# Pool-side waits before the indirect scatters and gathers of expert rows, in the shared-expert phase and the last phase

A Trainium2 kernel in raw Bass, reviewed for correctness before it was run.

## The reference

~~~python
import numpy as np
import jax
import jax.numpy as jnp
def _softmax(x, axis=-1):
    return jax.nn.softmax(x, axis=axis)
def _gelu(x):
    return jax.nn.gelu(x, approximate=True)
def _silu(x):
    return jax.nn.silu(x)
def _sigmoid(x):
    return jax.nn.sigmoid(x)
def _layernorm(x, axis=-1, eps=1e-05):
    m = jnp.mean(x, axis=axis, keepdims=True)
    v = jnp.var(x, axis=axis, keepdims=True)
    return (x - m) / jnp.sqrt(v + eps)
def _scatter_add(tgt, idx, src, axis=0):
    return tgt.at[idx].add(src)
def _segment_sum(src, seg, n):
    return jax.ops.segment_sum(src, seg, n)
kernel_name = 'mk_adj_ffn_d2_adj_r2_90f83a'
def setup_inputs(seed: int=0):
    np.random.seed(seed)
    _w = jnp.asarray
    def _rec_inputs():
        import jax
        import jax.numpy as jnp
        _gk = jax.random.key(seed)
        x = -0.0002928 + 1 * jax.random.normal(jax.random.fold_in(_gk, 1), (64, 128, 128), jnp.float32)
        _a = jax.random.bernoulli(jax.random.fold_in(_gk, 2), 0.03125, (64, 128, 128))
        adj = _a.astype(jnp.int32)
        return (x, adj)
    x, adj = _rec_inputs()
    def _L0_gnn_setup():
        import jax, jax.numpy as jnp
        import numpy as np
        NEG_BIG = -9000000000000000.0
        key = jax.random.key(seed)
        k1, k2, k3, k4 = jax.random.split(key, 4)
        B, N, F_in, F_out = (4, 2048, 128, 128)
        h = jax.random.normal(k1, (B, N, F_in), dtype=jnp.float32)
        adj = jax.random.randint(k2, (B, N, N), 0, 2, dtype=jnp.int32)
        bW = 1.414 * np.sqrt(6.0 / (F_in + F_out))
        W = jax.random.uniform(k3, (F_in, F_out), minval=-bW, maxval=bW, dtype=jnp.float32)
        ba = 1.414 * np.sqrt(6.0 / (2 * F_out + 1))
        a = jax.random.uniform(k4, (2 * F_out, 1), minval=-ba, maxval=ba, dtype=jnp.float32)
        return {'h': h, 'adj': adj, 'W': W, 'a': a}
    _L0_gnn_all = _L0_gnn_setup()
    _L0_gnn_in = {k: v for k, v in _L0_gnn_all.items() if k in ('W', 'a')}
    del _L0_gnn_all
    def _L0_ffn_setup():
        import jax, jax.numpy as jnp
        import numpy as np
        B, S, D, F, E, K = (8, 1024, 128, 512, 8, 2)
        key = jax.random.key(seed)
        ks = jax.random.split(key, 10)
        s = 0.02
        return {'x': jax.random.normal(ks[0], (B, S, D), dtype=jnp.float32), 'Wr': jax.random.normal(ks[1], (D, E), dtype=jnp.float32) * s, 'W1s': jax.random.normal(ks[2], (D, F), dtype=jnp.float32) * s, 'b1s': jnp.zeros((F,), dtype=jnp.float32), 'W2s': jax.random.normal(ks[3], (F, D), dtype=jnp.float32) * s, 'b2s': jnp.zeros((D,), dtype=jnp.float32), 'W1p': jax.random.normal(ks[4], (E, D, F), dtype=jnp.float32) * s, 'b1p': jnp.zeros((E, F), dtype=jnp.float32), 'W2p': jax.random.normal(ks[5], (E, F, D), dtype=jnp.float32) * s, 'b2p': jnp.zeros((E, D), dtype=jnp.float32)}
    _L0_ffn_all = _L0_ffn_setup()
    _L0_ffn_in = {k: v for k, v in _L0_ffn_all.items() if k in ('Wr', 'W1s', 'b1s', 'W2s', 'b2s', 'W1p', 'b1p', 'W2p', 'b2p')}
    del _L0_ffn_all
    def _L1_gnn_setup():
        import jax, jax.numpy as jnp
        import numpy as np
        ALPHA = 0.2
        NEG_PAD = jnp.float32(-2.0 ** 31)
        def _gru_cell(inp, h, w_ih, w_hh, b_ih, b_hh):
            H = h.shape[-1]
            gi = inp @ w_ih.T + b_ih
            gh = h @ w_hh.T + b_hh
            i_r, i_z, i_n = (gi[:, :H], gi[:, H:2 * H], gi[:, 2 * H:])
            h_r, h_z, h_n = (gh[:, :H], gh[:, H:2 * H], gh[:, 2 * H:])
            r = jax.nn.sigmoid(i_r + h_r)
            z = jax.nn.sigmoid(i_z + h_z)
            n = jnp.tanh(i_n + r * h_n)
            return (1.0 - z) * n + z * h
        key = jax.random.key(seed)
        ks = jax.random.split(key, 8)
        B, N, D = (8, 1024, 128)
        H = 128
        return {'adj_mask': jax.random.randint(ks[0], (B, N, N), 0, 2, dtype=jnp.int32), 'x': jax.random.normal(ks[1], (B, N, D), dtype=jnp.float32), 'W': jax.random.normal(ks[2], (D, H), dtype=jnp.float32) * (1.0 / np.sqrt(D)), 'a': jax.random.normal(ks[3], (2 * H, 1), dtype=jnp.float32) * 0.05, 'w_ih': jax.random.normal(ks[4], (3 * H, D), dtype=jnp.float32) * (1.0 / np.sqrt(D)), 'w_hh': jax.random.normal(ks[5], (3 * H, H), dtype=jnp.float32) * (1.0 / np.sqrt(H)), 'b_ih': jnp.zeros((3 * H,), dtype=jnp.float32), 'b_hh': jnp.zeros((3 * H,), dtype=jnp.float32)}
    _L1_gnn_all = _L1_gnn_setup()
    _L1_gnn_in = {k: v for k, v in _L1_gnn_all.items() if k in ('W', 'a', 'w_ih', 'w_hh', 'b_ih', 'b_hh')}
    del _L1_gnn_all
    def _L1_ffn_setup():
        import jax, jax.numpy as jnp
        import numpy as np
        B, K, D = (256, 16, 128)
        E = 32
        H = int(D * 0.25)
        key = jax.random.key(seed)
        ks = jax.random.split(key, 7)
        d_rs = D ** (-0.5)
        h_rs = H ** (-0.5)
        x = jax.random.normal(ks[0], (B, K, D), dtype=jnp.float32)
        router_w = jax.random.uniform(ks[1], (E, D), jnp.float32, -d_rs, d_rs)
        router_b = jax.random.uniform(ks[2], (E,), jnp.float32, -d_rs, d_rs)
        W1 = jax.random.uniform(ks[3], (E, D, H), jnp.float32, -h_rs, h_rs)
        b1 = jax.random.uniform(ks[4], (E, H), jnp.float32, -h_rs, h_rs)
        W2 = jax.random.uniform(ks[5], (E, H, D), jnp.float32, -d_rs, d_rs)
        b2 = jax.random.uniform(ks[6], (E, D), jnp.float32, -d_rs, d_rs)
        return {'x': x, 'router_w': router_w, 'router_b': router_b, 'W1': W1, 'b1': b1, 'W2': W2, 'b2': b2}
    _L1_ffn_all = _L1_ffn_setup()
    _L1_ffn_in = {k: v for k, v in _L1_ffn_all.items() if k in ('router_w', 'router_b', 'W1', 'b1', 'W2', 'b2')}
    del _L1_ffn_all
    return {'x': x, 'adj': adj, 'L0_gnn_W': _L0_gnn_in['W'], 'L0_gnn_a': _L0_gnn_in['a'], 'L0_ffn_Wr': _L0_ffn_in['Wr'], 'L0_ffn_W1s': _L0_ffn_in['W1s'], 'L0_ffn_b1s': _L0_ffn_in['b1s'], 'L0_ffn_W2s': _L0_ffn_in['W2s'], 'L0_ffn_b2s': _L0_ffn_in['b2s'], 'L0_ffn_W1p': _L0_ffn_in['W1p'], 'L0_ffn_b1p': _L0_ffn_in['b1p'], 'L0_ffn_W2p': _L0_ffn_in['W2p'], 'L0_ffn_b2p': _L0_ffn_in['b2p'], 'L1_gnn_W': _L1_gnn_in['W'], 'L1_gnn_a': _L1_gnn_in['a'], 'L1_gnn_w_ih': _L1_gnn_in['w_ih'], 'L1_gnn_w_hh': _L1_gnn_in['w_hh'], 'L1_gnn_b_ih': _L1_gnn_in['b_ih'], 'L1_gnn_b_hh': _L1_gnn_in['b_hh'], 'L1_ffn_router_w': _L1_ffn_in['router_w'], 'L1_ffn_router_b': _L1_ffn_in['router_b'], 'L1_ffn_W1': _L1_ffn_in['W1'], 'L1_ffn_b1': _L1_ffn_in['b1'], 'L1_ffn_W2': _L1_ffn_in['W2'], 'L1_ffn_b2': _L1_ffn_in['b2']}
def reference(x, adj, L0_gnn_W, L0_gnn_a, L0_ffn_Wr, L0_ffn_W1s, L0_ffn_b1s, L0_ffn_W2s, L0_ffn_b2s, L0_ffn_W1p, L0_ffn_b1p, L0_ffn_W2p, L0_ffn_b2p, L1_gnn_W, L1_gnn_a, L1_gnn_w_ih, L1_gnn_w_hh, L1_gnn_b_ih, L1_gnn_b_hh, L1_ffn_router_w, L1_ffn_router_b, L1_ffn_W1, L1_ffn_b1, L1_ffn_W2, L1_ffn_b2):
    import jax
    import jax.numpy as jnp
    def _L0_gnn_ref(h, adj, W, a):
        import jax, jax.numpy as jnp
        import numpy as np
        NEG_BIG = -9000000000000000.0
        F_out = W.shape[1]
        Wh = jnp.einsum('bnf,fo->bno', h, W)
        src = Wh @ a[:F_out, 0]
        dst = Wh @ a[F_out:, 0]
        e = jax.nn.leaky_relu(src[:, :, None] + dst[:, None, :], negative_slope=0.2)
        scores = jnp.where(adj > 0, e, jnp.float32(NEG_BIG))
        attention = jax.nn.softmax(scores, axis=2)
        h_prime = jnp.einsum('bij,bjo->bio', attention, Wh)
        return jax.nn.relu(h_prime)
    def _L0_ffn_ref(x, Wr, W1s, b1s, W2s, b2s, W1p, b1p, W2p, b2p):
        import jax, jax.numpy as jnp
        import numpy as np
        B, S, D, F, E, K = (8, 1024, 128, 512, 8, 2)
        gelu = lambda t: jax.nn.gelu(t, approximate=False)
        shared = gelu(x @ W1s + b1s) @ W2s + b2s
        rw = jax.nn.softmax(x @ Wr, axis=-1)
        topw, topi = jax.lax.top_k(rw, K)
        topw = topw / jnp.sum(topw, axis=-1, keepdims=True)
        mask = jnp.sum(jax.nn.one_hot(topi, E, dtype=topw.dtype) * topw[..., None], axis=-2)
        h = gelu(jnp.einsum('bsd,edf->bsef', x, W1p) + b1p)
        priv = jnp.einsum('bsef,efd->bsed', h, W2p) + b2p
        routed = jnp.einsum('bsed,bse->bsd', priv, mask)
        return shared + routed
    def _L1_gnn_ref(adj_mask, x, W, a, w_ih, w_hh, b_ih, b_hh):
        import jax, jax.numpy as jnp
        import numpy as np
        ALPHA = 0.2
        NEG_PAD = jnp.float32(-2.0 ** 31)
        def _gru_cell(inp, h, w_ih, w_hh, b_ih, b_hh):
            H = h.shape[-1]
            gi = inp @ w_ih.T + b_ih
            gh = h @ w_hh.T + b_hh
            i_r, i_z, i_n = (gi[:, :H], gi[:, H:2 * H], gi[:, 2 * H:])
            h_r, h_z, h_n = (gh[:, :H], gh[:, H:2 * H], gh[:, 2 * H:])
            r = jax.nn.sigmoid(i_r + h_r)
            z = jax.nn.sigmoid(i_z + h_z)
            n = jnp.tanh(i_n + r * h_n)
            return (1.0 - z) * n + z * h
        B, N, D = x.shape
        H = W.shape[1]
        Wh = jnp.einsum('bnd,dh->bnh', x, W)
        Wh1 = Wh @ a[:H, :]
        Wh2 = Wh @ a[H:, :]
        e = jax.nn.leaky_relu(Wh1 + jnp.swapaxes(Wh2, 1, 2), negative_slope=ALPHA)
        scores = jnp.where(adj_mask > 0, e, NEG_PAD)
        attention = jax.nn.softmax(scores, axis=2)
        graph_out = jnp.einsum('bnm,bmh->bnh', attention, Wh)
        out = _gru_cell(graph_out.reshape(-1, H), x.reshape(-1, H), w_ih, w_hh, b_ih, b_hh)
        return out.reshape(B, N, H)
    def _L1_ffn_ref(x, router_w, router_b, W1, b1, W2, b2):
        import jax, jax.numpy as jnp
        import numpy as np
        B, K, D = (256, 16, 128)
        E = 32
        H = int(D * 0.25)
        xf = x.reshape(-1, D)
        logits = xf @ router_w.T + router_b
        idx = jnp.argmax(logits, axis=-1)
        w1t = jnp.take(W1, idx, axis=0)
        h = jnp.einsum('nd,ndh->nh', xf, w1t) + jnp.take(b1, idx, axis=0)
        h = jax.nn.relu(h)
        w2t = jnp.take(W2, idx, axis=0)
        out = jnp.einsum('nh,nhd->nd', h, w2t) + jnp.take(b2, idx, axis=0)
        out = jax.nn.relu(out)
        return out.reshape(x.shape)
    x = x + _L0_gnn_ref(_layernorm(x, axis=-1), adj, L0_gnn_W, L0_gnn_a)
    x = x + _L0_ffn_ref(_layernorm(x, axis=-1), L0_ffn_Wr, L0_ffn_W1s, L0_ffn_b1s, L0_ffn_W2s, L0_ffn_b2s, L0_ffn_W1p, L0_ffn_b1p, L0_ffn_W2p, L0_ffn_b2p)
    x = x + _L1_gnn_ref(adj, _layernorm(x, axis=-1), L1_gnn_W, L1_gnn_a, L1_gnn_w_ih, L1_gnn_w_hh, L1_gnn_b_ih, L1_gnn_b_hh)
    x = x + _L1_ffn_ref(_layernorm(x, axis=-1), L1_ffn_router_w, L1_ffn_router_b, L1_ffn_W1, L1_ffn_b1, L1_ffn_W2, L1_ffn_b2)
    return x
_drawn_inputs = setup_inputs
def setup_inputs(seed=0):
    import zlib
    import numpy as np
    out = dict(_drawn_inputs(seed))
    spreads = {'L0_ffn_b1s': (0.0, 0.302),
     'L0_ffn_b2s': (0.0, 0.1),
     'L0_ffn_b1p': (0.0, 0.405),
     'L0_ffn_b2p': (0.0, 0.1),
     'L1_gnn_b_ih': (0.0, 0.1),
     'L1_gnn_b_hh': (0.0, 0.35)}
    factors = {'L1_ffn_b1': 7.204, 'L1_ffn_b2': 2.877}
    for name, (base, spread) in spreads.items():
        noise = np.random.default_rng([zlib.crc32(name.encode()), seed]).standard_normal(out[name].shape)
        drawn = base * np.exp(spread * noise) if base else spread * noise
        out[name] = jnp.asarray(drawn.astype(out[name].dtype))
    for name, factor in factors.items():
        out[name] = (out[name] * factor).astype(out[name].dtype)
    return out
~~~

## The kernel before

This version passed the check below.

Parts that the change does not touch are left out, as marked.

~~~python
from contextlib import ExitStack, contextmanager
import concourse.bass as bass
from concourse import mybir
P = 128
B = 64
GT = 4
G = B // GT
TOK = GT * P
U = 2
E0, F0, K0 = 8, 512, 2
FC = F0 // P
NP = B * P * K0 // P + E0
UT = 4
E1, H1 = 32, 32
EC = P // H1
C1 = E1 // EC
EPS = 1e-5
SLOPE = 0.2
BIG = 2.0 ** 60
F32 = mybir.dt.float32
F32R = mybir.dt.float32r
BF16 = mybir.dt.bfloat16
I32 = mybir.dt.int32
U32 = mybir.dt.uint32
ALU = mybir.AluOpType
ACT = mybir.ActivationFunctionType
AXX = mybir.AxisListType.X
# ... lines 28 to 34 left out
def phase_semaphores(nc, prefix):
    with ExitStack() as ctx:
        made = []
        def sem(name):
            made.append(ctx.enter_context(nc.semaphore(prefix + name)))
            return made[-1]
        yield sem
        with nc.Block() as block:
            @block.gpsimd
            def _(pool):
                for s in made:
# ... lines 46 to 102 left out
def setup(nc, ctx, K, W):
    with phase_semaphores(nc, "setup_") as sem, ExitStack() as tmp:
        def sb(name, shape, dt=F32):
            return tmp.enter_context(nc.sbuf_tensor(name, shape, dt))
# ... lines 107 to 112 left out
        ps = tmp.enter_context(nc.psum_tensor("setup_ps", [P, 2, 512], F32))
        ps2 = tmp.enter_context(nc.psum_tensor("setup_ps2", [P, 512], F32))
# ... lines 115 to 122 left out
        def _(sp):
            for dst, src in loads:
                sp.dma_start(dst, src).then_inc(loaded, 16)
        @block.gpsimd
        def _(pool):
            nc.gpsimd.memset(K.ident[:], 0.0).then_inc(zeroed, 1)
            nc.gpsimd.memset(K.nhalf[:], -0.5)
            nc.gpsimd.iota(K.iota_i[:], [[1, E1]], base=0, channel_multiplier=0).then_inc(iota_made, 1)
            pool.wait_ge(zeroed, 1)
            nc.gpsimd.affine_select(out=K.ident[:], in_=K.ident[:], compare_op=ALU.not_equal, fill=1.0, base=0,
                                    pattern=[[-1, P]], channel_multiplier=1).then_inc(ident_made, 1)
        @block.tensor
# ... lines 135 to 159 left out
class Constants:
    def __init__(self, ctx, nc):
        def sb(name, shape, dt=F32):
            return ctx.enter_context(nc.sbuf_tensor(name, shape, dt))
# ... lines 164 to 171 left out
def phase_a(nc, K, X, XNT, R, x, adj):
    with phase_semaphores(nc, "a_") as sem, ExitStack() as ctx:
        def sb(name, shape, dt=F32):
            return [ctx.enter_context(nc.sbuf_tensor(f"a_{name}{u}", shape, dt)) for u in range(U)]
        def bank(name):
            return [ctx.enter_context(nc.psum_tensor(f"a_{name}{u}", [P, 512], F32)) for u in range(U)]
# ... lines 178 to 180 left out
        T = Tiles(sb, E0, K0)
# ... lines 182 to 189 left out
        S = stages(sem, """
# ... lines 191 to 200 left out
        with nc.Block() as start:
            @start.gpsimd
            def _(pool):
                for s in S.values():
# ... lines 205 to 209 left out
        def _(sp):
# ... lines 211 to 227 left out
            for u in both:
                sp.wait_ge(rows_out[u], 16 * (G // U) + 16)
        @block.gpsimd
        def _(pool):
            with pool.Fori(0, G // U) as i:
                for u in both:
                    ready(pool, S["var"], i, u)
                    nc.gpsimd.tensor_tensor(T.rstd[u][:], T.var[u][:], K.nhalf[:], ALU.pow).then_inc(S["rstd"], 1)
                for u in both:
                    ready(pool, S["x1"], i, u)
                    nc.gpsimd.tensor_copy(X[:, bass.ds((U * i + u) * GT, GT), :], x1[u][:]).then_inc(S["x_kept"], 1)
                for u in both:
                    ready(pool, S["var1"], i, u)
                    nc.gpsimd.tensor_tensor(T.rstd[u][:], T.var[u][:], K.nhalf[:], ALU.pow).then_inc(S["rstd1"], 1)
                for u in both:
                    ready(pool, S["xnt1"], i, u)
                    nc.gpsimd.tensor_copy(XNT[:, bass.ds((U * i + u) * TOK, TOK)], xnt[u][:]).then_inc(S["kept"], 1)
        @block.vector
        def _(dve):
# ... lines 247 to 381 left out
class Routing:
    def __init__(self, ctx, nc):
        def sb(name, shape, dt=F32):
            return ctx.enter_context(nc.sbuf_tensor(name, shape, dt))
# ... lines 386 to 389 left out
        self.cleared = ctx.enter_context(nc.semaphore("rows_cleared"))
        self.rows = nc.dram_tensor("rows", (P, B, P), F32, kind="Internal").ap()
        self.sorted = nc.dram_tensor("sorted_rows", (NP * P, P), F32, kind="Internal").ap()
        self.routed = nc.dram_tensor("routed_rows", (NP * P, P), F32, kind="Internal").ap()
def clear_rows(nc, R):
    with nc.sbuf_tensor("no_rows", [P, NP * P // 4], F32) as zeros, phase_semaphores(nc, "clear_") as sem:
# ... lines 396 to 406 left out
def sort_picks(nc, K, R):
    with phase_semaphores(nc, "s_") as sem, ExitStack() as ctx:
        def sb(name, shape, dt=F32):
            return ctx.enter_context(nc.sbuf_tensor("s_" + name, shape, dt))
# ... lines 411 to 419 left out
        ps_rank = ctx.enter_context(nc.psum_tensor("s_ps_rank", [P, B, E0], F32))
        ps_count = ctx.enter_context(nc.psum_tensor("s_ps_count", [P, B, E0], F32))
        zeroed, masks_made, tile_made, hots_made, counted, step = (sem(n) for n in ("zeroed", "masks_made", "tile_made", "hots_made", "counted", "step"))
        block = ctx.enter_context(nc.Block())
        @block.gpsimd
        def _(pool):
            nc.gpsimd.iota(tile_i[:], [[1, NP]], base=0, channel_multiplier=0).then_inc(tile_made, 1)
            nc.gpsimd.memset(earlier_f[:], 1.0).then_inc(zeroed, 1)
            pool.wait_ge(zeroed, 1)
            nc.gpsimd.affine_select(out=earlier_f[:], in_=earlier_f[:], compare_op=ALU.is_gt, fill=0.0, base=0,
                                    pattern=[[1, P]], channel_multiplier=-1).then_inc(masks_made, 1)
        @block.tensor
# ... lines 432 to 461 left out
            nc.vector.tensor_copy(tiles[:], tiles_i[:])
            then(nc.vector.tensor_copy(ends[0][:], tiles_i[:]))
            end = running(ends, 0, E0)
            nc.vector.tensor_tensor(past[:], tile_f[:].unsqueeze(2).to_broadcast([1, NP, E0]),
                                    end[0:1].unsqueeze(1).to_broadcast([1, NP, E0]), ALU.is_ge)
            nc.vector.tensor_tensor(before[:], upto[:], count[:], ALU.subtract)
            then(nc.vector.tensor_tensor(first[:], end[:], tiles[:], ALU.subtract))
            nc.vector.tensor_reduce(expert_f[:], past[:], AXX, ALU.add)
            then(nc.vector.scalar_tensor_tensor(before[:], first[:].unsqueeze(1).to_broadcast([P, B, E0]), float(P), before[:],
                                                ALU.mult, ALU.add))
            nc.vector.tensor_scalar(R.expert[:], expert_f[:], float(E0 - 1), None, ALU.min)
            then(nc.vector.tensor_tensor(row[:], before[:], ps_rank[:], ALU.add))
            for k in range(K0):
                then(nc.vector.tensor_tensor(own[:], row[:], R.hot[k][:], ALU.mult))
                then(nc.vector.tensor_reduce(slot_f[:, :, k], own[:], AXX, ALU.add))
            nc.vector.tensor_copy(R.slot[:], slot_f[:])
class Experts:
    def __init__(self, ctx, nc):
        self.b = ctx.enter_context(nc.sbuf_tensor("e_b", [2, E0 * (F0 + P)], F32R))
        self.b1 = self.b[:, 0:E0 * F0].rearrange("o (e f) -> o e f", e=E0)
        self.b2 = self.b[:, E0 * F0:].rearrange("o (e f) -> o e f", e=E0)
        self.ones = ctx.enter_context(nc.sbuf_tensor("e_ones", [2, P], F32R))
    def hold_weights(self, ctx, nc):
        self.w = [ctx.enter_context(nc.sbuf_tensor(f"e_w_{h}", [P, 2 * E0, F0], F32R)) for h in "hl"]
def split_biases(nc, E, W):
    with phase_semaphores(nc, "eb_") as sem, ExitStack() as ctx:
        raw = ctx.enter_context(nc.sbuf_tensor("eb_raw", [2, E0 * (F0 + P)], F32))
        low = ctx.enter_context(nc.sbuf_tensor("eb_low", [2, E0 * (F0 + P)], F32R))
        ones = ctx.enter_context(nc.sbuf_tensor("eb_ones", [2, P], F32))
        loaded, high_made, low_made, moved, ones_made = (sem(n) for n in ("loaded", "high_made", "low_made", "moved", "ones_made"))
        block = ctx.enter_context(nc.Block())
        @block.sync
        def _(sp):
            for r in range(2):
                sp.dma_start(raw[r:r + 1, 0:E0 * F0], W["L0_ffn_b1p"]).then_inc(loaded, 16)
                sp.dma_start(raw[r:r + 1, E0 * F0:], W["L0_ffn_b2p"]).then_inc(loaded, 16)
        @block.gpsimd
        def _(pool):
            pool.wait_ge(low_made, 1)
            pool.dma_start(E.b[1:2], low[1:2]).then_inc(moved, 16)
            pool.wait_ge(moved, 16)
        @block.vector
        def _(dve):
            nc.vector.memset(ones[:], 1.0).then_inc(ones_made, 1)
            dve.wait_ge(ones_made, 1)
            nc.vector.tensor_copy(E.ones[:], ones[:])
            dve.wait_ge(loaded, 64)
            nc.vector.tensor_copy(E.b[:], raw[:]).then_inc(high_made, 1)
            dve.wait_ge(high_made, 1)
            nc.vector.tensor_tensor(low[:], raw[:], E.b[:].bitcast(F32), ALU.subtract).then_inc(low_made, 1)
def shared_expert(nc, K, X, XNT, R, E, W):
    with phase_semaphores(nc, "b_") as sem, ExitStack() as ctx:
        def sb(name, shape, dt=F32):
            return ctx.enter_context(nc.sbuf_tensor("b_" + name, shape, dt))
        w1_raw, w2_raw = sb("w1_raw", [P, F0]), sb("w2_raw", [P, FC, P])
        w1, w2 = [sb(f"w1_{h}", [P, F0], F32R) for h in "hl"], [sb(f"w2_{h}", [P, FC, P], F32R) for h in "hl"]
        b1, b2 = sb("b1", [P, FC]), sb("b2", [P, 1])
        raw = [sb(f"raw{k}", [P, F0]) for k in range(2)]
        rows = [sb(f"rows{k}", [P, GT, P]) for k in range(2)]
        slots = [sb(f"slots{k}", [P, GT * K0]) for k in range(2)]
        xs = [sb(f"x_{h}", [P, TOK], F32R) for h in "hl"]
        hidden = [sb(f"hidden{k}", [P, TOK]) for k in range(2)]
        hs = [[sb(f"hs{k}{h}", [P, TOK], F32R) for h in "hl"] for k in range(2)]
        total = sb("total", [P, TOK])
        def bank(name, n):
            return [ctx.enter_context(nc.psum_tensor(f"b_{name}{k}", [P, 512], F32)) for k in range(n)]
        ps_h, ps_y, ps_t = bank("ps_h", 3), bank("ps_y", 1)[0], bank("ps_t", 1)[0]
        PASSES = ((0, 0), (0, 1), (1, 0))
        w_loaded, w_high = sem("w_loaded"), sem("w_high")
        with ExitStack() as tmp:
            start = tmp.enter_context(nc.Block())
            @start.sync
            def _(sp):
                sp.dma_start(w1_raw[:], W["L0_ffn_W1s"]).then_inc(w_loaded, 16)
                sp.dma_start(w2_raw[:], W["L0_ffn_W2s"].rearrange("(c f) d -> f c d", c=FC)).then_inc(w_loaded, 16)
                sp.dma_start(b1[:], W["L0_ffn_b1s"]).then_inc(w_loaded, 16)
                sp.dma_start(b2[:], W["L0_ffn_b2s"]).then_inc(w_loaded, 16)
                sp.wait_ge(w_loaded, 64)
            @start.vector
            def _(dve):
                dve.wait_ge(w_loaded, 64)
                nc.vector.tensor_copy(w1[0][:], w1_raw[:])
                nc.vector.tensor_copy(w2[0][:], w2_raw[:]).then_inc(w_high, 1)
                dve.wait_ge(w_high, 1)
                nc.vector.tensor_tensor(w1[1][:], w1_raw[:], w1[0][:].bitcast(F32), ALU.subtract)
                nc.vector.tensor_tensor(w2[1][:], w2_raw[:], w2[0][:].bitcast(F32), ALU.subtract)
            @start.gpsimd
            def _(pool):
                pool.wait_ge(R.cleared, 64)
        x_high, x_low, h_ps, h_act, h_high, h_low, h_used = (sem(n) for n in ("x_high", "x_low", "h_ps", "h_act", "h_high", "h_low", "h_used"))
        y_out, out_ps, x_done = sem("y_out"), sem("out_ps"), sem("x_done")
        raw_in, rows_in, slots_in, scattered = ([sem(f"{n}{k}") for k in range(2)] for n in ("raw_in", "rows_in", "slots_in", "scattered"))
        raw_high, raw_low = sem("raw_high"), sem("raw_low")
        SCATTERS = 16 * GT * K0
        with nc.Block() as credits:
            @credits.gpsimd
            def _(pool):
                for s, n in ((h_ps, 1), (h_act, 3), (h_low, 2), (h_used, 2), (y_out, 1), (out_ps, 1), (x_done, 1)):
                    pool.sem_inc(s, n)
        block = ctx.enter_context(nc.Block())
        @block.sync
        def _(sp):
            def load(g, k):
                sp.dma_start(rows[k][:], R.rows[:, bass.ds(g * GT, GT), :]).then_inc(rows_in[k], 16)
                sp.dma_start(slots[k][:], R.slot[:, bass.ds(g * GT, GT), :].bitcast(F32).rearrange("p t k -> p (t k)")).then_inc(slots_in[k], 16)
                sp.dma_start(raw[k][:], W["L0_ffn_Wp"][:, bass.ds(g, 1), :].rearrange("p o f -> p (o f)")).then_inc(raw_in[k], 16)
            for k in range(2):
                load(k, k)
            with sp.Fori(1, G // 2) as i:
                for k in range(2):
                    sp.wait_ge(scattered[k], SCATTERS * i)
                    sp.wait_ge(raw_low, 2 * i + (k - 1))
                    load(2 * i + k, k)
            for k in range(2):
                sp.wait_ge(scattered[k], SCATTERS * (G // 2))
        @block.gpsimd
        def _(pool):
            with pool.Fori(0, G // 2) as i:
                for k in range(2):
                    pool.wait_ge(rows_in[k], 16 * i + 16)
                    pool.wait_ge(slots_in[k], 16 * i + 16)
                    for t in range(GT):
                        for j in range(K0):
                            n = K0 * t + j
                            pool.indirect_dma_start(R.sorted, bass.IndirectOffsetOnAxis(ap=slots[k][:, n:n + 1].bitcast(U32), axis=0),
                                                    rows[k][:, t, :], None).then_inc(scattered[k], 16)
        @block.tensor
        def _(pe):
            with pe.Fori(0, G) as g:
                def up(c):
                    if c == 0:
                        pe.wait_ge(x_low, g + 1)
                    pe.wait_ge(h_act, FC * g + (c + 1))
                    for n, (a, b) in enumerate(PASSES):
                        last = nc.tensor.matmul(ps_h[c % 3][:], w1[a][:, c * P:(c + 1) * P], xs[b][:], start=(n == 0), stop=(n == 2))
                    last.then_inc(h_ps, 1)
                def down(c):
                    if c == 0:
                        pe.wait_ge(y_out, g + 1)
                    pe.wait_ge(h_low, FC * g + (c + 3))
                    for n, (a, b) in enumerate(PASSES):
                        last = nc.tensor.matmul(ps_y[:], w2[a][:, c, :], hs[c % 2][b][:], start=(c == 0 and n == 0),
                                                stop=(c == FC - 1 and n == 2))
                    last.then_inc(h_used, 1)
                for c in range(FC + 2):
                    if c < FC:
                        up(c)
                    if c >= 2:
                        down(c - 2)
                pe.wait_ge(y_out, g + 2)
                pe.wait_ge(x_done, g + 1)
                for t in range(GT):
                    last = nc.tensor.transpose(ps_t[:, t * P:(t + 1) * P], total[:, t * P:(t + 1) * P], K.ident[:])
                last.then_inc(out_ps, 1)
        @block.scalar
        def _(act):
            with act.Fori(0, G // 2) as i:
                for k in range(2):
                    g = 2 * i + k
                    act.wait_ge(h_ps, FC * g + 1)
                    nc.scalar.copy(xs[0][:], XNT[:, bass.ds(g * TOK, TOK)]).then_inc(x_high, 1)
                    for c in range(FC):
                        act.wait_ge(h_ps, FC * g + (c + 2))
                        act.wait_ge(h_low, FC * g + (c + 1))
                        nc.scalar.activation(hidden[c % 2][:], ps_h[c % 3][:], ACT.Gelu, bias=b1[:, c:c + 1]).then_inc(h_act, 1)
                    act.wait_ge(h_used, FC * g + (FC + 2))
                    act.wait_ge(out_ps, g + 1)
                    nc.scalar.activation(total[:], ps_y[:], ACT.Identity, bias=b2[:]).then_inc(y_out, 1)
                    act.wait_ge(raw_in[k], 16 * i + 16)
                    nc.scalar.copy(E.w[0][:, bass.ds(g, 1), :].rearrange("p o f -> p (o f)"), raw[k][:]).then_inc(raw_high, 1)
        @block.vector
        def _(dve):
            with dve.Fori(0, G // 2) as i:
                for k in range(2):
                    g = 2 * i + k
                    dve.wait_ge(x_high, g + 1)
                    nc.vector.tensor_tensor(xs[1][:], XNT[:, bass.ds(g * TOK, TOK)], xs[0][:].bitcast(F32), ALU.subtract).then_inc(x_low, 1)
                    for c in range(FC):
                        dve.wait_ge(h_act, FC * g + (c + 4))
                        dve.wait_ge(h_used, FC * g + (c + 1))
                        nc.vector.tensor_copy(hs[c % 2][0][:], hidden[c % 2][:]).then_inc(h_high, 1)
                        dve.wait_ge(h_high, FC * g + (c + 1))
                        nc.vector.tensor_tensor(hs[c % 2][1][:], hidden[c % 2][:], hs[c % 2][0][:].bitcast(F32),
                                                ALU.subtract).then_inc(h_low, 1)
                    dve.wait_ge(raw_high, g + 1)
                    high = E.w[0][:, bass.ds(g, 1), :].rearrange("p o f -> p (o f)").bitcast(F32)
# ... lines 648 to 652 left out
def routed_experts(nc, K, R, E):
    with phase_semaphores(nc, "r_") as sem, ExitStack() as ctx:
        def sb(name, shape, dt=F32, n=2):
            return [ctx.enter_context(nc.sbuf_tensor(f"r_{name}{k}", shape, dt)) for k in range(n)]
        def bank(name, n=2):
            return [ctx.enter_context(nc.psum_tensor(f"r_{name}{k}", [P, 512], F32)) for k in range(n)]
# ... lines 659 to 667 left out
        NI = NP // UT
# ... lines 669 to 762 left out
                    for stage, ahead in ((round_rows, 1), (gelu, 0), (round_hidden, -1)):
                        a, b = tile_before(i, j + ahead)
                        if exists(a, b):
                            stage(a, b)
            round_rows(0, 0)
            body(0)
            with act.Fori(1, NI - 1) as i:
                body(i)
            body(NI - 1)
            round_hidden(NI - 1, UT - 1)
        @block.vector
        def _(dve):
            def rest_rows(i, j):
                after(dve, x_high, i, j)
                nc.vector.tensor_tensor(x_l[j % 2][:], ps_x[j % 2][:, 0:P], x_h[j % 2][:].bitcast(F32), ALU.subtract).then_inc(x_low, 1)
            def rest_hidden(i, j):
                after(dve, h_high, i, j)
                nc.vector.tensor_tensor(h_l[j % 2][:], ps_t[j % 2][:], h_h[j % 2][:].bitcast(F32), ALU.subtract).then_inc(h_low, 1)
            def take(i, j):
                after(dve, y_ps, i, j)
                if not isinstance(i, int) or i > 0:
                    dve.wait_ge(y_stored[j], 16 * i)
                nc.vector.tensor_copy(y[j][:], ps_y[j % 2][:, 0:P]).then_inc(y_sb, 1)
            def body(i):
                for j in range(UT):
                    for stage, ahead in ((rest_rows, 1), (rest_hidden, -1), (take, -2)):
                        a, b = tile_before(i, j + ahead)
                        if exists(a, b):
                            stage(a, b)
            rest_rows(0, 0)
            body(0)
            with dve.Fori(1, NI - 1) as i:
                body(i)
            body(NI - 1)
            rest_hidden(NI - 1, UT - 1)
            take(NI - 1, UT - 2)
            take(NI - 1, UT - 1)
def phase_c(nc, K, X, R, W, adj, out):
    with phase_semaphores(nc, "c_") as sem, ExitStack() as ctx:
        def one(name, shape, dt=F32):
            return ctx.enter_context(nc.sbuf_tensor("c_" + name, shape, dt))
        def sb(name, shape, dt=F32):
            return [one(f"{name}{u}", shape, dt) for u in range(U)]
        def bank(name):
            return [ctx.enter_context(nc.psum_tensor(f"c_{name}{u}", [P, 512], F32)) for u in range(U)]
        w_ih, w_hh, w_r1 = one("w_ih", [P, 3, P]), one("w_hh", [P, 3, P]), one("w_r1", [P, E1])
        b_ih, b_hh, b_gate = one("b_ih", [P, 3]), one("b_hh", [P, 3]), one("b_gate", [P, 2])
        b_r1 = one("b_r1", [P, E1])
        w1, b1 = one("w1", [P, C1, P]), one("b1", [P, C1])
        w2, b2 = one("w2", [P, C1, P]), one("b2", [E1, P])
        shut = one("shut", [E1, C1, P], BF16)
        T = Tiles(sb, E1, 1)
        adj_sb, closed = sb("adj", [P, GT, P], I32), sb("closed", [P, TOK], BF16)
        x2, x3, x4 = sb("x2", [P, GT, P]), sb("x3", [P, GT, P]), sb("x4", [P, GT, P])
        xnt, wh, scaled, score = sb("xnt", [P, TOK]), sb("wh", [P, GT, P]), sb("scaled", [P, TOK]), sb("score", [P, GT, P])
        neg_max, sums, inv = sb("neg_max", [P, GT]), sb("sums", [P, GT]), sb("inv", [P, GT])
        prob, prob_t, mixed = sb("prob", [P, GT, P]), sb("prob_t", [P, GT, P]), sb("mixed", [P, TOK])
        gate_r, gate_z, new = sb("gate_r", [P, TOK]), sb("gate_z", [P, TOK]), sb("new", [P, TOK])
        logit, hot_t, hot_m = sb("logit", [P, GT, E1]), sb("hot_t", [E1, TOK]), sb("hot_m", [E1, TOK], BF16)
        hidden = [sb(f"hidden{k}_", [P, TOK]) for k in range(2)]
        ps_t, ps_w, ps_e, ps_r = bank("ps_t"), bank("ps_w"), bank("ps_e"), bank("ps_r")
        both = range(U)
        slots, weight = sb("slots", [P, GT * K0]), sb("weight", [P, GT * K0])
        pick = sb("pick", [P, GT * K0, P])
        slots_in, weight_in, picked = ([sem(f"{n}{u}") for u in both] for n in ("slots_in", "weight_in", "picked"))
        PICKS = 16 * GT * K0
        S = stages(sem, """
            x2_first x2
            closed stats halves moments var rstd xn xnt_ps xnt wh_ps score_ps wh scaled score neg_max exp inv prob
            prob_t_ps prob_t mixed_ps mixed hn_ps r_ps z_ps in_ps gate_r gate_z hn reset pre new gap keep gru gru_ps x3
            stats1 halves1 moments1 var1 rstd1 xn1 xnt1_ps xnt1 logit_ps logit
            only_max only_eq only_key only_index only_hot hot_ps hot_t hot_m y y_t_ps x4""")
        up_ps, down_done, hidden_even, hidden_odd = sem("up_ps"), sem("down_done"), sem("hidden_even"), sem("hidden_odd")
        x_in, adj_in, out_done = [sem(f"x_in{u}") for u in both], [sem(f"adj_in{u}") for u in both], [sem(f"out{u}") for u in both]
        w_loaded, b_summed, shut_zero, shut_f32, shut_made = (sem(n) for n in ("w_loaded", "b_summed", "shut_zero", "shut_f32", "shut_made"))
        loads = [(w_ih[:], W["L1_gnn_w_ih"]), (w_hh[:], W["L1_gnn_w_hh"]), (b_ih[:], W["L1_gnn_b_ih"]), (b_hh[:], W["L1_gnn_b_hh"]),
                 (w_r1[:], W["L1_ffn_router_w"]), (b_r1[:], W["L1_ffn_router_b"].to_broadcast([P, E1])),
                 (w1[:], W["L1_ffn_W1"]), (b1[:], W["L1_ffn_b1"]), (w2[:], W["L1_ffn_W2"]), (b2[:], W["L1_ffn_b2"])]
        with ExitStack() as tmp:
            shut_f = tmp.enter_context(nc.sbuf_tensor("c_shut_f", [E1, C1 * P], F32))
            b_sum = tmp.enter_context(nc.sbuf_tensor("c_b_sum", [P, 2], F32))
            start = tmp.enter_context(nc.Block())
            @start.sync
            def _(sp):
                for dst, src in loads:
                    sp.dma_start(dst, src).then_inc(w_loaded, 16)
            @start.gpsimd
            def _(pool):
                for s in S.values():
                    pool.sem_inc(s, U)
                pool.sem_inc(hidden_even, U)
                pool.sem_inc(hidden_odd, U)
                pool.sem_inc(down_done, 2 * U)
                for u in both:
                    pool.sem_inc(out_done[u], 16)
                nc.gpsimd.memset(shut_f[:], 0.0).then_inc(shut_zero, 1)
                pool.wait_ge(shut_zero, 1)
                v = shut_f[:].rearrange("k (c e h) -> k c e h", c=C1, e=EC)
                nc.gpsimd.affine_select(out=v, in_=v, compare_op=ALU.not_equal, fill=BIG, base=0,
                                        pattern=[[-EC, C1], [-1, EC], [0, H1]], channel_multiplier=1).then_inc(shut_f32, 1)
            @start.vector
            def _(dve):
                dve.wait_ge(shut_f32, 1)
                nc.vector.tensor_copy(shut[:].rearrange("k c f -> k (c f)"), shut_f[:]).then_inc(shut_made, 1)
                dve.wait_ge(w_loaded, 16 * len(loads))
                nc.vector.tensor_tensor(b_sum[:], b_ih[:, 0:2], b_hh[:, 0:2], ALU.add).then_inc(b_summed, 1)
                dve.wait_ge(b_summed, 1)
                nc.vector.tensor_scalar(b_gate[:], b_sum[:], 0.5, None, ALU.mult)
        ad = adj.rearrange("b p f -> p b f")
        od = out.rearrange("b p f -> p b f")
        block = ctx.enter_context(nc.Block())
        def graphs(i, u):
            return bass.ds((U * i + u) * GT, GT)
        @block.sync
        def _(sp):
            def load(i, u):
                sp.dma_start(slots[u][:], R.slot[:, graphs(i, u), :].bitcast(F32).rearrange("p t k -> p (t k)")).then_inc(slots_in[u], 16)
                sp.dma_start(weight[u][:], R.weight[:, graphs(i, u), :].rearrange("p t k -> p (t k)")).then_inc(weight_in[u], 16)
                sp.dma_start(x2[u][:], X[:, graphs(i, u), :]).then_inc(x_in[u], 16)
                sp.dma_start(adj_sb[u][:], ad[:, graphs(i, u), :]).then_inc(adj_in[u], 16)
            def store(i, u):
                ready(sp, S["x4"], i, u)
                sp.dma_start(od[:, graphs(i, u), :], x4[u][:]).then_inc(out_done[u], 16)
            for u in both:
                load(0, u)
            with sp.Fori(0, G // U - 1) as i:
                for u in both:
                    ready(sp, S["closed"], i, u)
                    ready(sp, S["x3"], i, u)
                    sp.wait_ge(picked[u], PICKS * (i + 1))
                    load(i + 1, u)
                for u in both:
                    store(i, u)
            for u in both:
                store(G // U - 1, u)
            for u in both:
                sp.wait_ge(out_done[u], 16 * (G // U) + 16)
        @block.gpsimd
        def _(pool):
            def gather(i, u):
                pool.wait_ge(slots_in[u], 16 * i + 16)
                for t in range(GT):
                    for k in range(K0):
                        n = K0 * t + k
                        pool.indirect_dma_start(pick[u][:, n, :], None, R.routed,
                                                bass.IndirectOffsetOnAxis(ap=slots[u][:, n:n + 1].bitcast(U32), axis=0)
                                                ).then_inc(picked[u], 16)
            def powers(i, n):
                for u in both:
                    ready(pool, S["var" + n], i, u)
                    nc.gpsimd.tensor_tensor(T.rstd[u][:], T.var[u][:], K.nhalf[:], ALU.pow).then_inc(S["rstd" + n], 1)
            for u in both:
                gather(0, u)
            with pool.Fori(0, G // U - 1) as i:
                powers(i, "")
                powers(i, "1")
                for u in both:
                    ready(pool, S["x2"], i, u)
                    gather(i + 1, u)
            for n in ("", "1"):
                powers(G // U - 1, n)
        @block.vector
        def _(dve):
            with dve.Fori(0, G // U) as i:
                def close():
                    for u in both:
                        landed(dve, adj_in[u], i)
                        freed(dve, S["score_ps"], i, u)
                        nc.vector.tensor_scalar(closed[u][:], adj_sb[u][:].rearrange("p t f -> p (t f)"), 0.0, -BIG,
                                                ALU.is_le, ALU.mult).then_inc(S["closed"], 1)
                for k in range(K0):
                    for u in both:
                        if k == 0:
                            landed(dve, x_in[u], i)
                            landed(dve, weight_in[u], i)
                            dve.wait_ge(picked[u], PICKS * (i + 1))
                        else:
                            ready(dve, S["x2_first"], i, u)
                        for t in range(GT):
                            n = K0 * t + k
                            last = nc.vector.scalar_tensor_tensor(x2[u][:, t, :], pick[u][:, n, :], weight[u][:, n:n + 1], x2[u][:, t, :],
                                                                  ALU.mult, ALU.add)
                        last.then_inc(S["x2" if k else "x2_first"], 1)
                normalise(nc, dve, i, x2, T, S, "", lambda u: ready(dve, S["x2"], i, u), close)
                for u in both:
                    ready(dve, S["scaled"], i, u)
                    freed(dve, S["exp"], i, u)
                    nc.vector.tensor_tensor(score[u][:].rearrange("p t f -> p (t f)"), scaled[u][:], ps_e[u][:],
                                            ALU.max).then_inc(S["score"], 1)
                for u in both:
                    ready(dve, S["score"], i, u)
                    nc.vector.tensor_reduce(neg_max[u][:], score[u][:], AXX, ALU.max, negate=True).then_inc(S["neg_max"], 1)
                for u in both:
                    ready(dve, S["exp"], i, u)
                    nc.vector.reciprocal(inv[u][:], sums[u][:]).then_inc(S["inv"], 1)
                for u in both:
                    ready(dve, S["inv"], i, u)
                    for t in range(GT):
                        last = nc.vector.tensor_scalar(prob[u][:, t, :], prob[u][:, t, :], inv[u][:, t:t + 1], None, ALU.mult)
                    last.then_inc(S["prob"], 1)
                for u in both:
                    ready(dve, S["gate_r"], i, u)
                    ready(dve, S["hn"], i, u)
                    nc.vector.scalar_tensor_tensor(gate_r[u][:], gate_r[u][:], 1.0, new[u][:], ALU.add, ALU.mult).then_inc(S["reset"], 1)
                for u in both:
                    ready(dve, S["reset"], i, u)
                    ready(dve, S["in_ps"], i, u)
                    nc.vector.scalar_tensor_tensor(gate_r[u][:], gate_r[u][:], 0.5, ps_r[u][:], ALU.mult, ALU.add).then_inc(S["pre"], 1)
                for u in both:
                    ready(dve, S["new"], i, u)
                    nc.vector.tensor_tensor(mixed[u][:], xnt[u][:], new[u][:], ALU.subtract).then_inc(S["gap"], 1)
                for u in both:
                    ready(dve, S["gap"], i, u)
                    nc.vector.scalar_tensor_tensor(mixed[u][:], gate_z[u][:], 1.0, mixed[u][:], ALU.add, ALU.mult).then_inc(S["keep"], 1)
                for u in both:
                    ready(dve, S["keep"], i, u)
                    nc.vector.scalar_tensor_tensor(mixed[u][:], mixed[u][:], 0.5, new[u][:], ALU.mult, ALU.add).then_inc(S["gru"], 1)
                for u in both:
                    ready(dve, S["gru_ps"], i, u)
                    freed(dve, S["x4"], i, u)
                    nc.vector.tensor_tensor(x3[u][:].rearrange("p t f -> p (t f)"), x2[u][:].rearrange("p t f -> p (t f)"), ps_t[u][:],
                                            ALU.add).then_inc(S["x3"], 1)
                normalise(nc, dve, i, x3, T, S, "1", lambda u: ready(dve, S["x3"], i, u))
# ... lines 986 to 1135 left out
INPUTS = ["x", "adj", "L0_gnn_W", "L0_gnn_a", "L0_ffn_Wr", "L0_ffn_W1s", "L0_ffn_b1s", "L0_ffn_W2s", "L0_ffn_b2s", "L0_ffn_W1p",
          "L0_ffn_b1p", "L0_ffn_W2p", "L0_ffn_b2p", "L1_gnn_W", "L1_gnn_a", "L1_gnn_w_ih", "L1_gnn_w_hh", "L1_gnn_b_ih",
          "L1_gnn_b_hh", "L1_ffn_router_w", "L1_ffn_router_b", "L1_ffn_W1", "L1_ffn_b1", "L1_ffn_W2", "L1_ffn_b2"]
def two_gnn_moe_blocks(nc, W, out):
    with ExitStack() as ctx:
        X = ctx.enter_context(nc.sbuf_tensor("X", [P, B, P], F32))
        K = Constants(ctx, nc)
        setup(nc, ctx, K, W)
        R = Routing(ctx, nc)
        with ExitStack() as first:
            XNT = first.enter_context(nc.sbuf_tensor("XNT", [P, B * P], F32))
# ... lines 1147 to 1149 left out
            with ExitStack() as experts:
                E = Experts(experts, nc)
# ... lines 1152 to 1178 left out
def kernel(**inputs):
# ... lines 1180 to 1183 left out
    W = {n: nc.dram_tensor(n, a.shape, mybir.dt.from_np(a.dtype), kind="ExternalInput").ap() for n, a in arrays.items()}
    out = nc.dram_tensor("out", (B, P, P), F32, kind="ExternalOutput").ap()
# ... lines 1186 to 1188 left out
~~~

## The change

Each wait that Pool makes before issuing the indirect DMAs is now followed by a tiny Pool memset into a scratch column called `gate`. A real engine instruction then stands between the semaphore wait and the DMAs that read `slots`, `rows` or `R.routed`, or that overwrite `pick`. The scatter in `shared_expert` gets one gate per wait. The gather in `phase_c` gets one after the slot load and another after `x2` has consumed the previous picks.

~~~diff
--- before.py
+++ after.py
@@ -522,8 +522,9 @@
         xs = [sb(f"x_{h}", [P, TOK], F32R) for h in "hl"]
         hidden = [sb(f"hidden{k}", [P, TOK]) for k in range(2)]
         hs = [[sb(f"hs{k}{h}", [P, TOK], F32R) for h in "hl"] for k in range(2)]
         total = sb("total", [P, TOK])
+        gate = sb("gate", [P, 1])
         def bank(name, n):
             return [ctx.enter_context(nc.psum_tensor(f"b_{name}{k}", [P, 512], F32)) for k in range(n)]
         ps_h, ps_y, ps_t = bank("ps_h", 3), bank("ps_y", 1)[0], bank("ps_t", 1)[0]
         PASSES = ((0, 0), (0, 1), (1, 0))
@@ -578,9 +579,11 @@
         def _(pool):
             with pool.Fori(0, G // 2) as i:
                 for k in range(2):
                     pool.wait_ge(rows_in[k], 16 * i + 16)
+                    nc.gpsimd.memset(gate[:], 0.0)
                     pool.wait_ge(slots_in[k], 16 * i + 16)
+                    nc.gpsimd.memset(gate[:], 0.0)
                     for t in range(GT):
                         for j in range(K0):
                             n = K0 * t + j
                             pool.indirect_dma_start(R.sorted, bass.IndirectOffsetOnAxis(ap=slots[k][:, n:n + 1].bitcast(U32), axis=0),
@@ -823,8 +826,9 @@
         ps_t, ps_w, ps_e, ps_r = bank("ps_t"), bank("ps_w"), bank("ps_e"), bank("ps_r")
         both = range(U)
         slots, weight = sb("slots", [P, GT * K0]), sb("weight", [P, GT * K0])
         pick = sb("pick", [P, GT * K0, P])
+        gate = one("gate", [P, 1])
         slots_in, weight_in, picked = ([sem(f"{n}{u}") for u in both] for n in ("slots_in", "weight_in", "picked"))
         PICKS = 16 * GT * K0
         S = stages(sem, """
             x2_first x2
@@ -900,8 +904,9 @@
         @block.gpsimd
         def _(pool):
             def gather(i, u):
                 pool.wait_ge(slots_in[u], 16 * i + 16)
+                nc.gpsimd.memset(gate[:], 0.0)
                 for t in range(GT):
                     for k in range(K0):
                         n = K0 * t + k
                         pool.indirect_dma_start(pick[u][:, n, :], None, R.routed,
@@ -917,8 +922,9 @@
                 powers(i, "")
                 powers(i, "1")
                 for u in both:
                     ready(pool, S["x2"], i, u)
+                    nc.gpsimd.memset(gate[:], 0.0)
                     gather(i + 1, u)
             for n in ("", "1"):
                 powers(G // U - 1, n)
         @block.vector
~~~

## The check

The check is the build for the chip, then a run in the instruction-level simulator with its race detector on. The run must end, and the outputs must be finite and agree with the reference within bounds. The ways it can end:

A. it passes
B. a data race: two accesses to the same memory (SBUF, PSUM or DRAM) that nothing orders, a PSUM bank conflict among them
C. a semaphore race: a wait that different increments can meet, or an increment or clear that is not ordered with a wait and can change what the wait sees
D. deadlock or hang: instructions wait on each other for ever, whether the build finds the cycle, the simulator stops, or the run times out
E. NaN or inf turns up in an output or on the way
F. wrong values: finite, but they differ from the reference by more than the check allows
G. a read of memory that was never written or still holds another tile's data, or an access out of bounds
H. the build refuses the kernel: no space, an operand or instruction that the hardware rules do not allow, or a check of the builder such as low-precision accumulation
I. the chip stops the program with an error

## The review, before the run

**What changed.** There are two new [P, 1] fp32 tiles, both named `gate`, and four new `nc.gpsimd.memset(gate[:], 0.0)` sites. No semaphore, wait, DMA or existing operand changes. Any fault must come from the new tiles, from Pool's instruction stream, or from the allocation.

**Writers and readers of `gate`.** Only Pool writes it, and nothing reads it. No read-after-write, cross-engine conflict or uninitialised read is possible. What remains is write after write by Pool onto the same 128 words.
- In `shared_expert` the memset runs 8 trips × 2 halves × 2 = 32 times.
- In `phase_c` it runs 2 times before the loop and 7 × 2 × 2 = 28 times inside it.
- None carries `then_inc`. Between the `rows_in` gate and the `slots_in` gate stands only `pool.wait_ge(slots_in[k], 16 * i + 16)`, a DMA semaphore that says nothing about the first memset.

**Is that pair ordered?** This place deserves the least trust. The kernel is careful with same-engine order elsewhere, as in `pool.wait_ge(zeroed, 1)` before `affine_select`. The same-engine waits whose whole purpose is visible are read-after-write, where a consumer could see stale data.

For write after write the engine is in order. By the Trainium skill's "GPSIMD Engine Reference", core k serves the same 16 partitions of every instruction and starts the next one after its share of the last. Two memsets over identical partitions therefore land in program order on each core. The cross-core hazard on that page concerns reading what a different core wrote, and `gate` is never read.

The kernel that passed also relies on one engine rewriting one place without a wait. The three `PASSES` matmuls accumulate into one `ps_h` bank. That is TensorE, so it is only partial evidence. A detector demanding a semaphore for every same-engine overwrite would report the second memset on the first trip.

**Lifetime at block end.** The last memset has no semaphore, and its bytes are released when the phase's stack closes. The passing kernel already depends on the block boundary for this: the `tensor_tensor` writing `w2[1]` in the `start` block has no increment, and TensorE reads it in a later block.

**Counts.**
- `scattered[k]` gains 8 DMAs × 16 = 128 per trip, equal to `SCATTERS`. Unchanged.
- `picked[u]` gains 128 per gather, equal to `PICKS`, with 8 gathers per `u`. Unchanged.
- `rows_in` and `slots_in` rise by 16 per load and are waited for at `16 * i + 16`. Unchanged.
- The memsets wait on nothing new and signal nothing, so no cycle can form.

**Existing hazards around the DMAs.**
- `rows[k]` and `slots[k]` are reloaded only after `sp.wait_ge(scattered[k], SCATTERS * i)`.
- `pick[u]` is regathered only after `ready(pool, S["x2"], i, u)`.
- `slots[u]` in the last phase is reloaded after `picked[u]` reaches `PICKS * (i + 1)`.
- The memsets keep all these waits ahead of the DMAs in program order.

**Space and names.** During `shared_expert` the visible large tiles are X 32 KiB, XNT 32 KiB, `E.w` 64 KiB, `E.b` 20 KiB and about 38 KiB of `b_` tiles. That is about 186 KiB, against about 208 KiB usable by the skill's "SBUF — State Buffer". Four bytes more, even if padded, should fit beside the constants. The last phase is smaller. `b_gate` and `c_gate` do not collide with `c_b_gate`, `c_gate_r0` or `c_gate_z0`.

**Legality.** A Pool fp32 memset to SBUF is already used for `K.nhalf`. No PSUM is touched, and 4-byte words are aligned.

**Numerics.** `gate` feeds nothing, so no value changes.

The one open suspicion is how strictly the race detector treats Pool overwriting its own scratch. In-order execution per core, and the absence of any reader, favour acceptance.

Chances: A 58%, B 34%, C 1%, D 2%, E 0.5%, F 1%, G 0.5%, H 2.5%, I 0.5%.

Forecast: A

## The result

The version failed with a data race.

~~~text
RaceCondition: Single-core race (core 0)
WRITE(b_gate) without proper synchronization with prior op WRITE(b_gate) which is Pool instruction #78, but this WRITE is only synchronized with Pool instructions through #77.
Prior Instruction I-1181 :  PL Memset wait:S[b_rows_in0]>=R[Pool_tmp_1178] out=[dt.float32@b_gate_set:[[1, 128], [1, 1]]] mode=Const constant=0 
Current Instruction I-1183 :  PL Memset wait:S[b_slots_in0]>=R[Pool_tmp_1178] out=[dt.float32@b_gate_set:[[1, 128], [1, 1]]] mode=Const constant=0 
~~~

## The repair

A later version passed the same check. Against the failing version:

~~~diff
--- before.py
+++ after.py
@@ -544,26 +544,26 @@
                 nc.vector.tensor_copy(w1[0][:], w1_raw[:])
                 nc.vector.tensor_copy(w2[0][:], w2_raw[:]).then_inc(w_high, 1)
                 dve.wait_ge(w_high, 1)
                 nc.vector.tensor_tensor(w1[1][:], w1_raw[:], w1[0][:].bitcast(F32), ALU.subtract)
                 nc.vector.tensor_tensor(w2[1][:], w2_raw[:], w2[0][:].bitcast(F32), ALU.subtract)
             @start.gpsimd
             def _(pool):
                 pool.wait_ge(R.cleared, 64)
         x_high, x_low, h_ps, h_act, h_high, h_low, h_used = (sem(n) for n in ("x_high", "x_low", "h_ps", "h_act", "h_high", "h_low", "h_used"))
-        y_out, out_ps, x_done = sem("y_out"), sem("out_ps"), sem("x_done")
+        y_out, out_ps, x_done, gated = sem("y_out"), sem("out_ps"), sem("x_done"), sem("gated")
         raw_in, rows_in, slots_in, scattered = ([sem(f"{n}{k}") for k in range(2)] for n in ("raw_in", "rows_in", "slots_in", "scattered"))
         raw_high, raw_low = sem("raw_high"), sem("raw_low")
         SCATTERS = 16 * GT * K0
         with nc.Block() as credits:
             @credits.gpsimd
             def _(pool):
-                for s, n in ((h_ps, 1), (h_act, 3), (h_low, 2), (h_used, 2), (y_out, 1), (out_ps, 1), (x_done, 1)):
+                for s, n in ((h_ps, 1), (h_act, 3), (h_low, 2), (h_used, 2), (gated, 1), (y_out, 1), (out_ps, 1), (x_done, 1)):
                     pool.sem_inc(s, n)
         block = ctx.enter_context(nc.Block())
         @block.sync
         def _(sp):
             def load(g, k):
                 sp.dma_start(rows[k][:], R.rows[:, bass.ds(g * GT, GT), :]).then_inc(rows_in[k], 16)
                 sp.dma_start(slots[k][:], R.slot[:, bass.ds(g * GT, GT), :].bitcast(F32).rearrange("p t k -> p (t k)")).then_inc(slots_in[k], 16)
                 sp.dma_start(raw[k][:], W["L0_ffn_Wp"][:, bass.ds(g, 1), :].rearrange("p o f -> p (o f)")).then_inc(raw_in[k], 16)
             for k in range(2):
@@ -574,21 +574,21 @@
                     sp.wait_ge(raw_low, 2 * i + (k - 1))
                     load(2 * i + k, k)
             for k in range(2):
                 sp.wait_ge(scattered[k], SCATTERS * (G // 2))
         @block.gpsimd
         def _(pool):
             with pool.Fori(0, G // 2) as i:
                 for k in range(2):
                     pool.wait_ge(rows_in[k], 16 * i + 16)
-                    nc.gpsimd.memset(gate[:], 0.0)
                     pool.wait_ge(slots_in[k], 16 * i + 16)
-                    nc.gpsimd.memset(gate[:], 0.0)
+                    pool.wait_ge(gated, 2 * i + (k + 1))
+                    nc.gpsimd.tensor_tensor(gate[:], K.nhalf[:, 0:1], K.nhalf[:, 0:1], ALU.add).then_inc(gated, 1)
                     for t in range(GT):
                         for j in range(K0):
                             n = K0 * t + j
                             pool.indirect_dma_start(R.sorted, bass.IndirectOffsetOnAxis(ap=slots[k][:, n:n + 1].bitcast(U32), axis=0),
                                                     rows[k][:, t, :], None).then_inc(scattered[k], 16)
         @block.tensor
         def _(pe):
             with pe.Fori(0, G) as g:
                 def up(c):
@@ -821,19 +821,19 @@
         neg_max, sums, inv = sb("neg_max", [P, GT]), sb("sums", [P, GT]), sb("inv", [P, GT])
         prob, prob_t, mixed = sb("prob", [P, GT, P]), sb("prob_t", [P, GT, P]), sb("mixed", [P, TOK])
         gate_r, gate_z, new = sb("gate_r", [P, TOK]), sb("gate_z", [P, TOK]), sb("new", [P, TOK])
         logit, hot_t, hot_m = sb("logit", [P, GT, E1]), sb("hot_t", [E1, TOK]), sb("hot_m", [E1, TOK], BF16)
         hidden = [sb(f"hidden{k}_", [P, TOK]) for k in range(2)]
         ps_t, ps_w, ps_e, ps_r = bank("ps_t"), bank("ps_w"), bank("ps_e"), bank("ps_r")
         both = range(U)
         slots, weight = sb("slots", [P, GT * K0]), sb("weight", [P, GT * K0])
         pick = sb("pick", [P, GT * K0, P])
-        gate = one("gate", [P, 1])
+        gate, gated = one("gate", [P, 1]), sem("gated")
         slots_in, weight_in, picked = ([sem(f"{n}{u}") for u in both] for n in ("slots_in", "weight_in", "picked"))
         PICKS = 16 * GT * K0
         S = stages(sem, """
             x2_first x2
             closed stats halves moments var rstd xn xnt_ps xnt wh_ps score_ps wh scaled score neg_max exp inv prob
             prob_t_ps prob_t mixed_ps mixed hn_ps r_ps z_ps in_ps gate_r gate_z hn reset pre new gap keep gru gru_ps x3
             stats1 halves1 moments1 var1 rstd1 xn1 xnt1_ps xnt1 logit_ps logit
             only_max only_eq only_key only_index only_hot hot_ps hot_t hot_m y y_t_ps x4""")
         up_ps, down_done, hidden_even, hidden_odd = sem("up_ps"), sem("down_done"), sem("hidden_even"), sem("hidden_odd")
@@ -848,18 +848,19 @@
             start = tmp.enter_context(nc.Block())
             @start.sync
             def _(sp):
                 for dst, src in loads:
                     sp.dma_start(dst, src).then_inc(w_loaded, 16)
             @start.gpsimd
             def _(pool):
                 for s in S.values():
                     pool.sem_inc(s, U)
+                pool.sem_inc(gated, 1)
                 pool.sem_inc(hidden_even, U)
                 pool.sem_inc(hidden_odd, U)
                 pool.sem_inc(down_done, 2 * U)
                 for u in both:
                     pool.sem_inc(out_done[u], 16)
                 nc.gpsimd.memset(shut_f[:], 0.0).then_inc(shut_zero, 1)
                 pool.wait_ge(shut_zero, 1)
                 v = shut_f[:].rearrange("k (c e h) -> k c e h", c=C1, e=EC)
                 nc.gpsimd.affine_select(out=v, in_=v, compare_op=ALU.not_equal, fill=BIG, base=0,
@@ -899,37 +900,37 @@
                     store(i, u)
             for u in both:
                 store(G // U - 1, u)
             for u in both:
                 sp.wait_ge(out_done[u], 16 * (G // U) + 16)
         @block.gpsimd
         def _(pool):
             def gather(i, u):
                 pool.wait_ge(slots_in[u], 16 * i + 16)
-                nc.gpsimd.memset(gate[:], 0.0)
+                pool.wait_ge(gated, U * i + (u + 1))
+                nc.gpsimd.tensor_tensor(gate[:], K.nhalf[:, 0:1], K.nhalf[:, 0:1], ALU.add).then_inc(gated, 1)
                 for t in range(GT):
                     for k in range(K0):
                         n = K0 * t + k
                         pool.indirect_dma_start(pick[u][:, n, :], None, R.routed,
                                                 bass.IndirectOffsetOnAxis(ap=slots[u][:, n:n + 1].bitcast(U32), axis=0)
                                                 ).then_inc(picked[u], 16)
             def powers(i, n):
                 for u in both:
                     ready(pool, S["var" + n], i, u)
                     nc.gpsimd.tensor_tensor(T.rstd[u][:], T.var[u][:], K.nhalf[:], ALU.pow).then_inc(S["rstd" + n], 1)
             for u in both:
                 gather(0, u)
             with pool.Fori(0, G // U - 1) as i:
                 powers(i, "")
                 powers(i, "1")
                 for u in both:
                     ready(pool, S["x2"], i, u)
-                    nc.gpsimd.memset(gate[:], 0.0)
                     gather(i + 1, u)
             for n in ("", "1"):
                 powers(G // U - 1, n)
         @block.vector
         def _(dve):
             with dve.Fori(0, G // U) as i:
                 def close():
                     for u in both:
                         landed(dve, adj_in[u], i)
~~~

## Which parts matter

Each of these was run through the same check:

- only the part of the repair at lines 553 to 553 (from `y_out, out_ps, x_done = sem("y_out"), sem("out_ps"), sem("x_done")`) of the failing version: failed with a data race, as before
- only the part of the repair at lines 830 to 830 (from `gate = one("gate", [P, 1])`) of the failing version: failed with a data race, as before
- the repair without its part at lines 560 to 560 (from `for s, n in ((h_ps, 1), (h_act, 3), (h_low, 2), (h_used, 2), (y_out, 1`) of the failing version: deadlocked ("DeadlockException: Deadlock detected! / simulate(): machine quiescent with 6 timeline(s) still parked — deadlock: /   core 0 I-1187: parked on SemWait { wait: SyncWait { sync_type: semaphore, id: 193, ant_name: Some("b_gated"), wait_mode: sem_ge_reg, wait_value: None, wait_reg: Some("Pool_tmp_1184") }, receive_overhead_ns: 35 }")
- the repair without its part at lines 583 to 585 (from `nc.gpsimd.memset(gate[:], 0.0)`) of the failing version: failed with a data race, as before
- the repair without its part at lines 857 to 857 (from `pool.sem_inc(hidden_even, U)`) of the failing version: deadlocked ("DeadlockException: Deadlock detected! / simulate(): machine quiescent with 11 timeline(s) still parked — deadlock: /   core 0 I-3397: parked on SemWait { wait: SyncWait { sync_type: semaphore, id: 231, ant_name: Some("c_closed"), wait_mode: sem_ge_reg, wait_value: None, wait_reg: Some("SP_tmp_3394") }, receive_overhead_ns: 0 }")
- the repair without its part at lines 908 to 926 (from `nc.gpsimd.memset(gate[:], 0.0)`) of the failing version: failed with a data race ("RaceCondition: Single-core race (core 0) / WRITE(c_gate) without proper synchronization with prior op WRITE(c_gate) which is Pool instruction #224, but this WRITE is only synchronized with Pool instructions through #223. / Prior Instruction I-3490 :  PL Memset wait:S[c_slots_in0]>=16 out=[dt.float32@c_gate_set:[[1, 128], [1, 1]]] mode=Const constant=0 ")

## Why

**The fault.** In each of the two phases `gate` is one [P, 1] column that Pool writes again and again, and none of the four memsets carries an increment. In `shared_expert` the code is:

- `pool.wait_ge(rows_in[k], 16 * i + 16)`
- `nc.gpsimd.memset(gate[:], 0.0)`
- `pool.wait_ge(slots_in[k], 16 * i + 16)`
- `nc.gpsimd.memset(gate[:], 0.0)`

The second memset waits only on `slots_in[k]`, which a load DMA on the sync queue raises. That count says nothing about whether the first memset has finished.

The tool message shows this pair. I-1181 is the memset waiting on `b_rows_in0`, and I-1183 is the memset waiting on `b_slots_in0`, so k is 0. The prior write is Pool instruction #78, and the current one is "only synchronized with Pool instructions through #77". Being earlier in the same queue is not accepted as order. The wait register hides the trip. This pair is the first to write `gate`, and it already has the fault at i = 0.

`phase_c` has the same fault. The run without lines 908 to 926 got past `shared_expert` and raced on `c_gate`. The prior write, I-3490, waits on `S[c_slots_in0]>=16`, which is `gather(0, 0)` before the loop. The next write in code order is the memset of `gather(0, 1)`, behind `slots_in[1]`. The printed text ends before the current instruction, so that partner is inferred. If it is right, eight indirect DMA issues between the writes order nothing either.

**What removes it.** Each remaining write gets `.then_inc(gated, 1)` and a wait before it.

- `shared_expert`: the wait is `gated >= 2 * i + (k + 1)`. One credit plus the 2i + k earlier writes gives exactly that value, so every earlier write has completed.
- `phase_c`: `gather(i, u)` waits for `U * i + (u + 1)`, which is one credit plus the U·i + u earlier gathers.

This is a cure. Each write is held until the previous one signals completion.

**What the part runs decide.**

- Declaring `gated` alone (553 or 830) changes nothing: the race stays.
- Without 583 to 585, the race in `shared_expert` stays.
- Without 908 to 926, the race in `phase_c` stays.
- Without the credit at 560, Pool's `pool.wait_ge(gated, ...)` comes first in code order, and the `tensor_tensor` that increments `gated` stands behind it on the same engine. The first wait needs 1 and finds 0, so Pool waits for itself. The message names `b_gated`.
- Without the credit at 857, the same happens in `gather(0, 0)`. Pool's wait stands before its own increment and the gather's DMAs, so `picked` never rises. DVE's wait on `picked` stands before `normalise`, to which `close` is passed, so `closed` is not made. The printed waiter is SP on `c_closed`, at the end of that chain. Pool's own park is inferred from the code.

The credits therefore serve the new wait. They do not themselves remove the race.

**Not settled.** No run separates the change from memset to a `tensor_tensor` on `K.nhalf`, or the drop from two gates to one. By the counts, a memset with the same wait and increment should also do (not run). Dropping a memset without the semaphore was not run. Removing all the gates gives back the earlier version, which passed.

## On a chip

Harm on a chip is unlikely: every write stores the same 0.0 to the same words and nothing reads `gate`, so either order leaves the same bytes. This rests on the code and on the Trainium skill's "GPSIMD Engine Reference", whose measured hazard is a read of partitions that a different core wrote. No chip run is shown.

## The review in hindsight

The review found the right place and named the cause, then chose A. It called the pair the place of least trust, noted that the `slots_in` wait "says nothing about the first memset", and wrote that a strict detector "would report the second memset on the first trip". That is the fault that was reported.

The step that went wrong is letting "Two memsets over identical partitions therefore land in program order on each core" decide the forecast. That sentence argues about the machine, while the check asks whether a wait proves completion. That in-order issue would satisfy the detector was assumed. The support offered, three `PASSES` matmuls into one bank, is TensorE accumulation and shows nothing about Pool writing SBUF, as the review half admitted.

The printed code pointed the other way. In SBUF scratch that it rewrites, waits stand between one write and the next. `hidden[c % 2]` is rewritten only after `act.wait_ge(h_low, ...)`, and the DVE step that raises `h_low` comes after a wait on `h_act`, which the earlier write raised. Pool's `T.rstd[u]` is written with an increment each time, and each rewrite stands behind a `ready` on `var1` or, on the next trip, on `var`; the DVE part of that chain is in lines left out. `gate` was rewritten in a loop with no `then_inc` on any writer, and no Pool instruction that could signal for the first write stands between the reported pair, so the wait between them could not cover it.

The counts, space and numerics were sound.

## What to carry to other kernels

When a dummy or scratch write is added on an engine other than TensorE, list every later write to the same bytes, on the same engine too, and find the wait, explicit drain or block boundary that proves the earlier write complete. A wait on a semaphore that no chain of waits ties to that write does not do this, and a tile that nobody reads still races under this check. A write in a loop with no increment on it, or on a later instruction of its engine before the next write, is a sign to look for. If a self-wait is added, count its starting credit: where the first wait needs 1 and finds 0, it blocks its own increment. One run here named such a wait, and a second deadlocked in a way that fits it.
